# A change to a kernel

A Trainium2 kernel in raw Bass. Each change is traced through the code before it is run; then its result is given, and at the end why.

## The inputs

From the reference program:

~~~python
kernel_name = 'mk_gnn_resnorm_d4_gnn_r16_e4ee1d'
~~~

The reference program's inputs, by name, type and shape:

~~~text
x: float32 [6250, 64]
src: int32 [200000]
dst: int32 [200000]
edge_attr_16: float32 [200000, 16]
edge_attr_8: float32 [200000, 8]
edge_weight: float32 [200000]
L0_gnn_W_rad1: float32 [8, 64]
L0_gnn_b_rad1: float32 [64]
L0_gnn_W_rad2: float32 [64, 64]
L0_gnn_b_rad2: float32 [64]
L0_gnn_W_sph1: float32 [16, 64]
L0_gnn_b_sph1: float32 [64]
L0_gnn_W_sph2: float32 [64, 64]
L0_gnn_b_sph2: float32 [64]
L0_gnn_Wq: float32 [64, 64]
L0_gnn_Wk: float32 [64, 64]
L0_gnn_Wv: float32 [64, 64]
L2_gnn_W1: float32 [32, 68]
L2_gnn_b1: float32 [32]
L2_gnn_W2: float32 [6, 32]
L2_gnn_b2: float32 [6]
L3_gnn_W1: float32 [64, 64]
L3_gnn_b1: float32 [64]
L3_gnn_W2: float32 [64, 64]
L3_gnn_b2: float32 [64]
~~~

## The kernel

This version passes the check below. Parts that the changes do not touch are left out, as marked.

~~~python
import concourse.bass as bass
from concourse import mybir
from contextlib import ExitStack, nullcontext
import numpy as np
F32, BF16, I32, I16, U8 = mybir.dt.float32, mybir.dt.bfloat16, mybir.dt.int32, mybir.dt.int16, mybir.dt.uint8
ALU, ACT, AX = mybir.AluOpType, mybir.ActivationFunctionType, mybir.AxisListType
N_NODES, D = 6250, 64
N_EDGES = 200000
# ... lines 9 to 22 stand in the diff
    made = {}
    def __init__(self, nc):
# ... lines 25 to 41 left out
def by_rows(eng, to, of, landed):
    for rows in (slice(0, MOST), slice(MOST, NL)):
        eng.dma_start(to[rows], of[rows]).then_inc(landed, 16)
ZERO_DMAS = 2 * NB
ZERO_EARLY = 72
ZERO_BY_ACT = 86
def fill_zeros(eng, sorted_rows, zeros, zeroed, begin, end):
# ... lines 49 to 70 stand in the diff
        ps_o = [pb(f"ps_o{u}", [128, 512]) for u in two]
        cols_in, rows_in, tables_in, step = sem("cols_in"), sem("rows_in"), sem("tables_in"), sem("step")
        cols_read, rows_ready, rows_out = sem("cols_read"), sem("rows_ready"), sem("rows_out")
# ... lines 74 to 76 left out
        with nc.Block() as blk:
            @blk.gpsimd
            def _(pool):
                pool.memset(zeros[:], 0.0).then_inc(zeros_made, 1)
            @blk.scalar
            def _(act):
                act.wait_ge(zeros_made, 1)
# ... lines 84 to 106 stand in the diff
                    b, e = groups[i]
                    pe.wait_ge(turned_sb, i + 1)
# ... lines 109 to 128 left out
            def _(dve):
                n = [0]
                def link(ins):
                    n[0] += 1
                    ins.then_inc(step, 1)
                    dve.wait_ge(step, n[0])
# ... lines 135 to 155 left out
                def parts(to, whole):
                    left = rest.rearrange("p (b d) -> p b d", d=whole.shape[2])
                    link(dve.tensor_copy(to[:, :, 0, :], whole))
# ... lines 159 to 165 stand in the diff
                places(1, block_s, True)
                link(dve.tensor_scalar(tbl[:, :, 1], lane, 1.0, None, ALU.add))
                link(dve.tensor_copy(tbl[:, :, 5], node))
                link(dve.tensor_copy(tbl[:, :, 2], weight))
# ... lines 170 to 181 stand in the diff
                dve.scalar_tensor_tensor(key16, block_d, float(NB), block_s, ALU.mult, ALU.add).then_inc(rows_ready, 1)
                dve.wait_ge(rows_ready, 1)
                dve.wait_ge(kept, NB // 2)
                half = NB // 2
# ... lines 186 to 192 stand in the diff
        sb = lambda name, shape, dt: ctx.enter_context(nc.sbuf_tensor(f"sort_{name}", shape, dt))
# ... lines 194 to 234 stand in the diff
        ps_m = [pb(f"ps_m{u}", [128, 512]) for u in two]
        ps_f = pb("ps_f", [128, 512])
        const_in, made = sem("const_in"), sem("made")
        loaded = [sem(f"loaded{u}") for u in two]
# ... lines 239 to 242 left out
        padded, taken = sem.of_pool_dma("padded"), sem("taken")
        H = G // 2
        N_CONST = 16 * 12
# ... lines 246 to 271 stand in the diff
                        sp.wait_ge(rows_read, 2 * it + (u + 1))
# ... lines 273 to 279 stand in the diff
                for u in two:
                    pool.memset(rows[u][:], 0.0)
                pool.memset(one_cols[:], 1.0)
                pool.memset(so_far[:], 0.0)
                pool.memset(count[0][:], 0.0)
                pool.memset(ones[:], 1.0).then_inc(made, 1)
                pool.wait_ge(zeroed, 16 * ZERO_DMAS)
                with pool.Fori(0, NG // 2) as it:
                    for u in two:
                        pool.wait_ge(rows_ready, 2 * it + (u + 1))
                        pool.sem_inc(taken, 1)
                        for j in range(G):
                            pool.indirect_dma_start(
                                out=sorted_rows, out_offset=bass.IndirectOffsetOnAxis(row_at[u][:, j:j + 1], 0),
                                in_=rows[u][:, j, :], in_offset=None,
                                bounds_check=N_SLOTS + SPILL_ROWS - 1, oob_is_err=False).then_inc(stored[u], 16)
                pool.wait_ge(rows_ready, NG + 1)
# ... lines 297 to 303 stand in the diff
                pool.wait_ge(padded, 32)
            @blk.scalar
            def _(act):
                fill_zeros(act, sorted_rows, zeros, zeroed, ZERO_EARLY, ZERO_BY_ACT)
                act.wait_ge(const_in, N_CONST)
                def group(n, first):
                    u = 1 if first == 1 else n[1]
                    n = n[0]
                    for j in range(G):
                        if j in (1, 3):
                            h = j // 2
# ... lines 315 to 321 stand in the diff
                group((0, 0), 0)
                group((1, 1), 1)
# ... lines 324 to 327 left out
            def _(pe):
# ... lines 329 to 332 left out
                def group(n, it, u, first):
                    pe.wait_ge(loaded[u], 64 * it + 64)
# ... lines 335 to 348 stand in the diff
                        nc.tensor.matmul(ps_c[0:NB, 0:NB], hot_d[u][:, j, :], hot_s[u][:, j, :], start=False,
                                         stop=True, skip_group_check=True).then_inc(counted, 1)
# ... lines 351 to 353 left out
                            prefixes(n)
                        if j == H:
# ... lines 356 to 370 stand in the diff
                with pe.Fori(1, NG // 2) as it:
                    for u in two:
# ... lines 373 to 375 left out
            def _(dve):
# ... lines 377 to 380 left out
                def group_hots(g, it, u, first):
                    g_is_0 = isinstance(g, int) and g == 0
                    dve.wait_ge(loaded[u], 64 * it + 64)
                    if not first:
                        dve.wait_ge(mixed, g - 1)
                    dve.tensor_copy(grp[u][:, :, 0:8], tbl[:, bass.ds(g * G, G), :]).then_inc(step, 1)
                    dve.wait_ge(step, 1 if g_is_0 else STEPS * g - (STEPS - 2))
                    dve.scalar_tensor_tensor(grp[u][:, :, 8], grp[u][:, :, 6], float(NB), grp[u][:, :, 7],
# ... lines 389 to 397 stand in the diff
                    ins.then_inc(step, 1)
                    dve.wait_ge(step, value)
                STEPS = 12
                def places(g, it, u, done):
                    at = STEPS * g + 2 if done else STEPS * g + 1
                    k = [0]
                    def nxt(ins):
# ... lines 405 to 417 stand in the diff
                    dve.tensor_scalar(spills[:], rank[:], float(CAP), None, ALU.is_ge).then_inc(flagged, 1)
# ... lines 419 to 430 stand in the diff
                    nxt(dve.tensor_tensor(spill_row[:], spill_ps[:, 0, :], spill_ps[:, 1, :], ALU.subtract))
                    nxt(dve.tensor_tensor(spill_row[:], spill_row[:], upto[:], ALU.add))
                    nxt(dve.scalar_tensor_tensor(spill_row[:], spill_row[:], float(N_SLOTS), slot_row[:],
                                                 ALU.add, ALU.subtract))
                    nxt(dve.tensor_tensor(spill_row[:], spill_row[:], spills[:], ALU.mult))
                    dve.tensor_tensor(row_at[u][:], spill_row[:], slot_row[:], ALU.add).then_inc(rows_ready, 1)
# ... lines 437 to 444 left out
                    places(2 * it, it, 0, 1)
                places(NG - 1, NG // 2 - 1, 1, 0)
                at = STEPS * NG
                dve.tensor_scalar(pad_f[:, 0:1], lane_col[:], so_far[:, 0:1], float(N_SLOTS), ALU.add, ALU.add)
                link(dve.tensor_scalar(pad_f[:, 1:2], lane_col[:], so_far[:, 0:1], float(N_SLOTS + TE), ALU.add, ALU.add),
                     at + 1)
                dve.tensor_copy(pad_at[:], pad_f[:]).then_inc(rows_ready, 1)
                dve.wait_ge(rows_ready, NG + 1)
                dve.tensor_scalar(pad_f[:, 0:1], so_far[:], 1.0 / TE, -0.496, ALU.mult, ALU.add)
# ... lines 454 to 461 stand in the diff
        pb = lambda name, shape: ctx.enter_context(nc.psum_tensor(f"{tag}_{name}", shape, F32))
        sem = ctx.enter_context(Semaphores(nc))
        two = range(2)
# ... lines 465 to 470 left out
        with nc.Block() as blk:
# ... lines 472 to 485 left out
            def _(pe):
                pe.sem_inc(kept, 2)
                with pe.Fori(0, NB // 2) as it:
                    for u in two:
                        pe.wait_ge(staged, 2 * it + (u + 1))
                        pe.sem_inc(taken, 1)
                        nc.tensor.transpose(ps_t[u][0:D, 0:NL], block[u][:], ident[0:NL, 0:NL]).then_inc(turned, 1)
# ... lines 493 to 507 left out
S_LOAD = 2 * Q_LOAD
# ... lines 509 to 513 left out
def build_graph(nc, sorted_rows, q_parts, kv_parts, iota1, ident16, node_sums, w_all, hot_rows, src_rows, counts,
# ... lines 515 to 517 left out
    with ExitStack() as ctx:
        sb = lambda name, shape, dt: ctx.enter_context(nc.sbuf_tensor(f"graph_{name}", shape, dt))
        pb = lambda name, shape, dt=F32: ctx.enter_context(nc.psum_tensor(f"graph_{name}", shape, dt))
        sem = ctx.enter_context(Semaphores(nc))
        two = range(2)
        edges = [sb(f"edges{b}", [128, 2, S_LOAD, ROW], F32) for b in two]
        lanes = [sb(f"lanes{b}", [128, 2, 2, S_LOAD], BF16) for b in two]
# ... lines 525 to 539 left out
        loaded = [sem(f"loaded{b}") for b in two]
# ... lines 541 to 553 left out
        class Quad:
# ... lines 555 to 566 left out
            def rows(self):
# ... lines 568 to 572 left out
            def src(self):
                h = self.load % (QUADS // Q_LOAD)
                return slice(h * S_LOAD, (h + 1) * S_LOAD)
        with nc.Block() as blk:
# ... lines 577 to 684 left out
            def _(pe):
# ... lines 686 to 695 left out
                def count(x):
                    for v in two:
                        if x.it is not None or x.g >= 1:
                            pe.wait_ge(counts_sb, 2 * x.n + (v - 1))
                        for t in two:
                            dst, src = (hot[x.b][:, e, t, x.j, :, v] for e in two)
# ... lines 702 to 755 left out
            def _(dve):
# ... lines 757 to 795 left out
                def message(x):
# ... lines 797 to 799 left out
                    dve.tensor_tensor(parts[x.g % RING][:, :, 0:D].rearrange("p b (a c) -> p b a c", c=8),
                                      ps_kv[x.g % 2][:, :, D:2 * D].rearrange("p b (a c) -> p b a c", c=8),
                                      alpha[:].rearrange("p (b a) -> p b a", b=4).unsqueeze(3)
                                      .to_broadcast([128, 4, 8, 8]), ALU.mult).then_inc(msgs, 1)
# ... lines 804 to 809 left out
                dve.tensor_copy(iota2[:], iota1[:].unsqueeze(2).to_broadcast([128, 128, 2])).then_inc(iota_made, 1)
# ... lines 811 to 835 left out
YB = NB + 1
def spill_messages(nc, io, sorted_rows, qkv_rows, y_rows, y_sb, n_spilled, ident):
    YW = D + 2
    with ExitStack() as ctx:
        sb = lambda name, shape, dt: ctx.enter_context(nc.sbuf_tensor(f"spill_{name}", shape, dt))
        pb = lambda name, shape, dt=F32: ctx.enter_context(nc.psum_tensor(f"spill_{name}", shape, dt))
        sem = ctx.enter_context(Semaphores(nc))
        edges = sb("edges", [TE, ROW], F32)
        before = sb("before", [TE, TE], F32)
        lane_col = sb("lane_col", [TE, 1], F32)
        zeros = sb("zeros", [TE, YB * YW], F32)
        dst_at, src_at, to = sb("dst_at", [TE, 1], I32), sb("src_at", [TE, 1], I32), sb("to", [TE, 1], I32)
        of_dst, of_src = sb("of_dst", [TE, 3 * D], F32), sb("of_src", [TE, 3 * D], F32)
        same, earlier = sb("same", [TE, TE], F32), sb("earlier", [TE, TE], F32)
# ... lines 850 to 854 left out
        const, cleared, loaded, ids = (sem(n) for n in ("const", "cleared", "loaded", "ids"))
        row_ids, matched, summed, ready = (sem(n) for n in ("row_ids", "matched", "summed", "ready"))
        rows, added = sem.of_pool_dma("spill_rows"), sem.of_pool_dma("spill_added")
        step, taken, y_in = sem("step"), sem("taken"), sem("y_in")
# ... lines 859 to 865 stand in the diff
                by_rows(sp, y_rows.rearrange("(p b) c -> p (b c)", b=YB), zeros, const)
                with sp.Fori(0, n) as t:
                    sp.wait_ge(added, 16 * t)
                    sp.sem_inc(taken, 1)
                    sp.dma_start(edges[:], sorted_rows[bass.ds(N_SLOTS + t * TE, TE), :]).then_inc(loaded, 16)
                sp.wait_ge(added, 16 * n)
                sp.sem_inc(taken, 1)
                by_rows(sp, y_sb, y_rows[0:N_NODES, :].rearrange("(p b) c -> p (b c)", b=NB), y_in)
# ... lines 874 to 880 stand in the diff
                    pool.wait_ge(ids, t + 1)
                    pool.sem_inc(taken, 1)
                    pool.indirect_dma_start(out=of_dst[:], out_offset=None, in_=qkv_rows,
                                            in_offset=bass.IndirectOffsetOnAxis(dst_at[:, 0:1], 0)).then_inc(rows, 16)
                    pool.indirect_dma_start(out=of_src[:], out_offset=None, in_=qkv_rows,
                                            in_offset=bass.IndirectOffsetOnAxis(src_at[:, 0:1], 0)).then_inc(rows, 16)
                    pool.wait_ge(ready, t + 1)
                    pool.sem_inc(taken, 1)
                    pool.indirect_dma_start(out=y_rows, out_offset=bass.IndirectOffsetOnAxis(to[:, 0:1], 0),
                                            in_=total[:], in_offset=None, compute_op=ALU.add).then_inc(added, 16)
# ... lines 891 to 897 stand in the diff
                                     ident[0:TE, 0:TE], start=True, stop=True).then_inc(row_ids, 1)
                    pe.wait_ge(matched, t + 1)
# ... lines 900 to 906 stand in the diff
                    def link(ins):
                        k[0] += 1
                        ins.then_inc(step, 1)
                        dve.wait_ge(step, t * 9 + k[0])
                    dve.wait_ge(loaded, 16 * t + 16)
# ... lines 912 to 921 left out
                    dve.wait_ge(rows, 32 * t + 32)
# ... lines 923 to 955 left out
def layer_norm(nc, tag, x, add, scale, tmp, out=None, out_rows=None):
    with ExitStack() as ctx:
        sb = lambda name, shape, dt: ctx.enter_context(nc.sbuf_tensor(f"{tag}_{name}", shape, dt))
# ... lines 959 to 967 left out
                def link(ins):
                    n[0] += 1
                    ins.then_inc(step, 1)
                    dve.wait_ge(step, n[0])
# ... lines 972 to 991 left out
class Chain:
    def __init__(self, eng, sem, k, size):
        self.eng, self.sem, self.k, self.size, self.n = eng, sem, k, size, 0
    def __call__(self, ins):
        self.n += 1
        ins.then_inc(self.sem, 1)
        self.eng.wait_ge(self.sem, self.k * self.size + self.n if self.size else self.n)
# ... lines 999 to 1008 left out
LOADS = ((0, 20), (20, 50))
class Spilled:
    ZB = 3
    def __init__(self, nc, ctx, sem, tag, io, sorted_rows, rows, y_rows, n_pairs, ident, gather, scatter, factor,
                 start_rows=None):
        sb = lambda name, shape, dt: ctx.enter_context(nc.sbuf_tensor(f"{tag}_{name}", shape, dt))
        self.nc, self.io, self.sorted_rows, self.rows, self.y_rows, self.ident = nc, io, sorted_rows, rows, y_rows, ident
        self.n_pairs, self.gather, self.scatter, self.factor = n_pairs, gather, scatter, factor
        self.start_rows = start_rows
        self.edges = sb("edges", [TE, 2, ROW], F32)
        self.before, self.lane_col = sb("before", [TE, TE], F32), sb("lane_col", [TE, 1], F32)
        self.zeros = sb("zeros", [TE, YB // self.ZB * D if start_rows is None else D], F32)
        self.from_at, self.to = sb("from_at", [TE, 2], I32), sb("to", [TE, 2], I32)
        self.of_node = sb("of_node", [TE, 2, D], F32)
        self.same, self.earlier = sb("same", [TE, 2, TE], F32), sb("earlier", [TE, 2, TE], F32)
# ... lines 1024 to 1027 left out
            sem(n) for n in ("const", "cleared", "ids", "row_ids", "matched", "summed", "ready", "spill_step", "taken"))
        self.table = sem("table")
# ... lines 1030 to 1036 stand in the diff
    def write_table(self, eng, xs):
        by_rows(eng, self.rows.rearrange("(p b) d -> p (b d)", b=NB), xs[:].rearrange("p b d -> p (b d)"), self.table)
    def clear(self, pool, first):
        if first:
            pool.memset(self.zeros[:], 0.0).then_inc(self.cleared, 1)
            pool.wait_ge(self.cleared, 1)
        pool.dma_start(self.y_rows.rearrange("(p z b) c -> p z (b c)", z=self.ZB, b=YB // self.ZB),
                       self.zeros[:].unsqueeze(1).to_broadcast([TE, self.ZB, YB // self.ZB * D])).then_inc(self.zeroed, 16)
    def begin(self, pool, y_sb, made):
        pool.memset(self.zeros[:], 0.0).then_inc(self.cleared, 1)
        pool.wait_ge(self.cleared, 1)
        pool.dma_start(self.y_rows[N_NODES:N_NODES + TE, :], self.zeros[:]).then_inc(self.zeroed, 16)
        pool.wait_ge(made, 1)
        for to in (self.y_rows[0:N_NODES, :], self.start_rows):
            pool.dma_start(to.rearrange("(p b) c -> p (b c)", b=NB), y_sb[:].rearrange("p b d -> p (b d)"))\
                .then_inc(self.zeroed, 16)
    def begin_again(self, pool):
        pool.dma_start(self.y_rows[0:N_NODES, :].rearrange("(p b) c -> p (b c)", b=NB),
                       self.start_rows.rearrange("(p b) c -> p (b c)", b=NB)).then_inc(self.zeroed, 16)
    def on_pool(self, pool, k, n, y_sb):
        pool.wait_ge(self.table, 32 * k + 32)
        pool.wait_ge(self.zeroed, 16 * k + (16 if self.start_rows is None else 48))
        with pool.Fori(0, n) as t:
# ... lines 1060 to 1067 left out
            for i in range(2):
                pool.indirect_dma_start(out=self.of_node[:, i, :], out_offset=None, in_=self.rows,
                                        in_offset=bass.IndirectOffsetOnAxis(self.from_at[:, i:i + 1], 0))\
# ... lines 1071 to 1101 left out
            def link(ins):
                i[0] += 1
                ins.then_inc(self.step, 1)
                dve.wait_ge(self.step, m * STEPS + i[0])
# ... lines 1106 to 1143 left out
def spread(nc, tag, n_passes, matrix, gather, scatter, io, sorted_rows, rows, y_rows, n_pairs,
# ... lines 1145 to 1151 left out
    with ExitStack() as ctx:
        sb = lambda name, shape, dt: ctx.enter_context(nc.sbuf_tensor(f"{tag}_{name}", shape, dt))
        pb = lambda name, shape, dt=F32: ctx.enter_context(nc.psum_tensor(f"{tag}_{name}", shape, dt))
        sem = ctx.enter_context(Semaphores(nc))
        two = range(2)
# ... lines 1157 to 1160 left out
        loaded = [[sem(f"mat_loaded{u}{h}") for h in two] for u in two]
# ... lines 1162 to 1264 left out
                    def link(ins):
                        i[0] += 1
                        ins.then_inc(step, 1)
                        dve.wait_ge(step, at + i[0])
# ... lines 1269 to 1309 left out
def smooth(nc, io, sorted_rows, rows, y_rows, n_pairs, ident, ident16, x, out, dinv, xs, parts, y_sb, w_all, hot_rows,
# ... lines 1311 to 1320 left out
    with ExitStack() as ctx:
        sb = lambda name, shape, dt: ctx.enter_context(nc.sbuf_tensor(f"smooth_{name}", shape, dt))
        pb = lambda name, shape, dt=F32: ctx.enter_context(nc.psum_tensor(f"smooth_{name}", shape, dt))
        sem = ctx.enter_context(Semaphores(nc))
        two = range(2)
        hot = [[sb(f"hot{u}{i}", [128, (b - a) // 2, 128, 2], BF16) for i, (a, b) in enumerate(LOADS)] for u in two]
        src = [[sb(f"src{u}{i}", [128, b - a, 128], HOT) for i, (a, b) in enumerate(LOADS)] for u in two]
# ... lines 1328 to 1542 left out
                    def link(ins):
                        i[0] += 1
                        ins.then_inc(step, 1)
                        dve.wait_ge(step, at + i[0])
# ... lines 1547 to 1641 left out
def coefficients(nc, io, x, tmp, coeff):
    P, HD2 = 6, 32
    M = N_NODES * D
    with ExitStack() as ctx:
        sb = lambda name, shape, dt=F32: ctx.enter_context(nc.sbuf_tensor(f"coeff_{name}", shape, dt))
        pb = lambda name, shape: ctx.enter_context(nc.psum_tensor(f"coeff_{name}", shape, F32))
        sem = ctx.enter_context(Semaphores(nc))
        w1, w1t, w2t = sb("w1", [HD2, D + 4]), sb("w1t", [D, HD2]), sb("w2t", [HD2, P])
        b1, b2, ones = sb("b1", [HD2, 1]), sb("b2", [NL, P]), sb("ones", [NL, NL])
        by_feature, whole, mean, sq = sb("by_feature", [NL, D]), sb("whole", [NL, 1]), sb("mean", [NL, 1]), sb("sq", [NL, 1])
        feature_mean, stats, prod = sb("feature_mean", [D, 1]), sb("stats", [HD2, 4]), sb("prod", [HD2, 4])
        h, top, e, total = sb("h", [HD2, 1]), sb("top", [NL, 1]), sb("e", [NL, P]), sb("total", [NL, 1])
        ps_f, ps_m, ps_v, ps_h = (pb(n, [128, 512]) for n in ("ps_f", "ps_m", "ps_v", "ps_h"))
        ps_c = pb("ps_c", [128, 512])
        loaded, step, product, acted, cleared = (sem(n) for n in ("loaded", "step", "product", "acted", "cleared"))
# ... lines 1657 to 1721 left out
        sb = lambda name, shape, dt: ctx.enter_context(nc.sbuf_tensor(f"poly_{name}", shape, dt))
# ... lines 1723 to 1777 left out
def load_layer3(nc, io, w, bias):
    with ExitStack() as ctx:
        loaded = ctx.enter_context(Semaphores(nc))("w3_loaded")
        with nc.Block() as blk:
            @blk.sync
            def _(sp):
                for i in range(2):
                    sp.dma_start(w[i][:], io[f"L3_gnn_W{i + 1}"]).then_inc(loaded, 16)
                    sp.dma_start(bias[i][:], io[f"L3_gnn_b{i + 1}"].rearrange("(a n) -> a n", a=1)
                                 .to_broadcast([NL, D])).then_inc(loaded, 16)
# ... lines 1788 to 1795 stand in the diff
    src_rows = dram("src_rows", [NB, 128, NB, 128], HOT)
    counts = dram("counts", [NB, 128, NB, 128], U8)
    counts_t = dram("counts_t", [NB, 128, NB, 128], U8)
    Semaphores.made = {}
    with ExitStack() as ctx:
        sb = lambda name, shape, dt, c=ctx: c.enter_context(nc.sbuf_tensor(name, shape, dt))
        n_spilled = sb("n_spilled", [TE, 1], I32)
        n_pairs = sb("n_pairs", [TE, 1], I32)
        x = sb("x", [NL, NB, D], F32)
        ident = sb("ident", [128, 128], F32)
        ident16 = sb("ident16", [128, 128], BF16)
        iota1 = sb("iota1", [128, 128], BF16)
# ... lines 1808 to 1824 stand in the diff
            y0_rows = dram("y0_rows", [NL * YB, D + 2], F32)
            y0 = sb("y0", [NL, NB * (D + 2)], F32, graph)
            spill_messages(nc, io, sorted_rows, qkv_rows, y0_rows, y0[:], n_spilled, ident)
# ... lines 1828 to 1839 left out
        rows = dram("rows", [N_NODES, D], F32)
# ... lines 1841 to 1860 left out
def kernel(**inputs):
    import numpy as np
# ... lines 1863 to 1869 stand in the diff
    a["L2_gnn_W1_t"], a["L2_gnn_W2_t"] = (np.ascontiguousarray(a[n].T) for n in ("L2_gnn_W1", "L2_gnn_W2"))
    a["iota"] = np.tile(np.arange(128, dtype=np.float32), (128, 1))
    a["lanes"] = np.arange(128, dtype=np.float32).reshape(128, 1)
# ... lines 1873 to 1876 left out
    io = {n: nc.dram_tensor(f"in_{n}", v.shape, mybir.dt.from_np(v.dtype), kind="ExternalInput").ap()
          for n, v in a.items()}
# ... lines 1879 to 1882 left out
~~~

## The check

Each version is built for the chip and then run in the instruction-level simulator with its race detector on. The run must end, and the outputs must be finite and agree with the reference within bounds. A version can fail by a data race, a semaphore race, a deadlock, NaN or inf, wrong values, a read of memory that it has not written, or a refusal by the build. The simulator fills memory that was never written with NaN and refuses most reads of bytes that still belong to an earlier tile.

## Change 1, to the kernel above

~~~diff
--- before.py
+++ after.py
@@ -9,14 +9,16 @@
 NB = 50
 NL = N_NODES // NB
 TE = 125
-NT = N_EDGES // TE
+ST = 128
 G = 8
+NT = -(-N_EDGES // (ST * 2 * G)) * 2 * G
 NG = NT // G
+N_PADDED = NT * ST
 CAP = 128
 ROW = 70
 DST_LANE, SRC_LANE, W, ONE, DST, SRC = 64, 65, 66, 67, 68, 69
 N_SLOTS = NB * CAP * NB
-SPILL_ROWS = N_EDGES + 384
+SPILL_ROWS = N_PADDED + 384
 HID = 64
 HOT = BF16
 class Semaphores:
@@ -49,22 +51,23 @@
     view = sorted_rows[0:N_SLOTS, :].rearrange("(k b) c -> k (b c)", b=NB // 2)
     for b in range(begin, end):
         eng.dma_start(view[b * CAP:(b + 1) * CAP, :], zeros[:]).then_inc(zeroed, 16)
-def front(nc, io, tbl, key_rows, block_rows, sorted_rows, zeros, zeroed, x, ident, ident16, iota1, w_qkv, qkv, q_parts,
-          kv_parts, qkv_rows, node_sums):
+def front(nc, io, tbl, key_rows, block_rows, sorted_rows, zeros, zeroed, x, ident, ident16, iota1, w_qkv, qkv, q_whole,
+          kv_whole, qkv_rows, node_sums):
     QUAD = 4
     with ExitStack() as ctx:
         sb = lambda name, shape, dt: ctx.enter_context(nc.sbuf_tensor(f"front_{name}", shape, dt))
         pb = lambda name, shape: ctx.enter_context(nc.psum_tensor(f"front_{name}", shape, F32))
         sem = ctx.enter_context(Semaphores(nc))
         two = range(2)
-        under_kv = kv_parts[:].rearrange("p b i d -> p (b i d)").bitcast(F32)
-        under_q = q_parts[:].rearrange("p b i d -> p (b i d)").bitcast(F32)
+        under_kv = kv_whole[:].rearrange("p b i d -> p (b i d)").bitcast(F32)
+        under_q = q_whole[:].rearrange("p b i d -> p (b i d)").bitcast(F32)
         ends = under_kv[:, 0:2 * NT].bitcast(I32).rearrange("p (e t) -> p e t", e=2)
         node, lane, block_d, block_s = (under_kv[:, i * NT:(i + 1) * NT] for i in range(2, 6))
         weight = under_q[:, 0:NT]
         key16 = under_q[:, NT:NT + NT // 2].bitcast(I16)
         block16 = under_q[:, 2 * NT:2 * NT + NT // 2].bitcast(BF16)
         rest = node_sums[:].rearrange("p b c -> p (b c)")[:, 0:NB * D]
+        q_parts, kv_parts = q_whole[0:NL], kv_whole[0:NL]
         iota_f = sb("iota_f", [128, 128], F32)
         xt = [sb(f"xt{u}", [D, QUAD * NL], F32) for u in two]
         ps_t = [pb(f"ps_t{u}", [128, 512]) for u in two]
@@ -84,23 +87,23 @@
                 fill_zeros(act, sorted_rows, zeros, zeroed, 0, ZERO_EARLY)
             @blk.sync
             def _(sp):
-                by_rows(sp, ends[:, 0, :], io["dst_cols"], cols_in)
-                by_rows(sp, ends[:, 1, :], io["src_cols"], cols_in)
-                by_rows(sp, weight, io["weight_cols"], cols_in)
+                sp.dma_start(ends[:, 0, :], io["dst_cols"]).then_inc(cols_in, 16)
+                sp.dma_start(ends[:, 1, :], io["src_cols"]).then_inc(cols_in, 16)
+                sp.dma_start(weight, io["weight_cols"]).then_inc(cols_in, 16)
                 by_rows(sp, x[:], io["x"].rearrange("(p b) d -> p b d", b=NB), tables_in)
                 for i, name in enumerate(("Wq", "Wk", "Wv")):
                     sp.dma_start(w_qkv[:, i * D:(i + 1) * D], io[name]).then_inc(tables_in, 16)
                 sp.dma_start(ident[:], io["ident"]).then_inc(tables_in, 16)
                 sp.dma_start(iota_f[:], io["iota"]).then_inc(tables_in, 16)
                 sp.wait_ge(cols_read, 2)
-                by_rows(sp, ends[:, 0, :], io["dst"].rearrange("(q c) -> q c", q=NL), rows_in)
-                by_rows(sp, ends[:, 1, :], io["src"].rearrange("(q c) -> q c", q=NL), rows_in)
+                sp.dma_start(ends[:, 0, :], io["dst"].rearrange("(q c) -> q c", q=ST)).then_inc(rows_in, 16)
+                sp.dma_start(ends[:, 1, :], io["src"].rearrange("(q c) -> q c", q=ST)).then_inc(rows_in, 16)
                 sp.wait_ge(kept, NB // 2)
                 by_rows(sp, qkv_rows.rearrange("(p b) d -> p (b d)", b=NB), qkv[:].rearrange("p b d -> p (b d)"), rows_out)
                 sp.wait_ge(rows_ready, 1)
-                by_rows(sp, key_rows.rearrange("(q c) -> q c", q=NL), key16, rows_out)
-                by_rows(sp, block_rows.rearrange("(q c) -> q c", q=NL), block16, rows_out)
-                sp.wait_ge(rows_out, 96)
+                sp.dma_start(key_rows.rearrange("(q c) -> q c", q=ST), key16).then_inc(rows_out, 16)
+                sp.dma_start(block_rows.rearrange("(q c) -> q c", q=ST), block16).then_inc(rows_out, 16)
+                sp.wait_ge(rows_out, 64)
             @blk.tensor
             def _(pe):
                 def products(i):
@@ -159,7 +162,7 @@
                     link(dve.tensor_tensor(left, whole, to[:, :, 0, :], ALU.subtract))
                     link(dve.tensor_copy(to[:, :, 1, :], left))
                     link(dve.tensor_tensor(to[:, :, 2, :], left, to[:, :, 1, :], ALU.subtract))
-                dve.wait_ge(cols_in, 96)
+                dve.wait_ge(cols_in, 48)
                 places(0, block_d, True)
                 link(dve.tensor_scalar(tbl[:, :, 0], lane, 1.0, None, ALU.add))
                 link(dve.tensor_copy(tbl[:, :, 4], node))
@@ -170,12 +173,16 @@
                 link(dve.tensor_scalar(tbl[:, :, 3], weight, 0.0, 1.0, ALU.mult, ALU.add))
                 link(dve.tensor_copy(tbl[:, :, 6], block_d))
                 link(dve.tensor_copy(tbl[:, :, 7], block_s))
+                full, part = N_EDGES // ST, N_EDGES % ST
+                for columns in (slice(0, 2), slice(3, 4)):
+                    dve.memset(tbl[part:ST, full:full + 1, columns], 0.0)
+                    link(dve.memset(tbl[:, full + 1:NT, columns], 0.0))
                 dve.wait_ge(tables_in, 112)
                 for i in range(len(groups) + 1):
                     keep(i)
                 dve.tensor_scalar(iota1[:], iota_f[:], 1.0, None, ALU.add)
                 dve.tensor_copy(ident16[:], ident[:])
-                dve.wait_ge(rows_in, 64)
+                dve.wait_ge(rows_in, 32)
                 places(0, block_d, False)
                 places(1, block_s, False)
                 link(dve.tensor_copy(block16, block_d))
@@ -186,7 +193,7 @@
                 for h in two:
                     at = slice(h * half, (h + 1) * half)
                     parts(kv_parts[:, at], qkv[:, at, D:3 * D])
-                dve.wait_ge(rows_out, 96)
+                dve.wait_ge(rows_out, 64)
                 parts(q_parts, qkv[:, :, 0:D])
 def sort_edges(nc, io, tbl, key_rows, block_rows, sorted_rows, zeros, zeroed, n_spilled, n_pairs):
     with ExitStack() as ctx:
@@ -194,41 +201,41 @@
         pb = lambda name, shape: ctx.enter_context(nc.psum_tensor(f"sort_{name}", shape, F32))
         sem = ctx.enter_context(Semaphores(nc))
         two = range(2)
-        iota_blocks = sb("iota_blocks", [TE, NB], F32)
-        tri = sb("tri", [TE, 2, TE], F32)
-        before = sb("before", [TE, 2, TE], BF16)
-        ones = sb("ones", [TE, TE], BF16)
+        iota_blocks = sb("iota_blocks", [ST, NB], F32)
+        tri = sb("tri", [ST, 2, ST], F32)
+        before = sb("before", [ST, 2, ST], BF16)
+        ones = sb("ones", [ST, ST], BF16)
         w1 = sb("w1", [24, 128], F32)
         b1 = sb("b1", [128, 1], F32)
         w2 = sb("w2", [128, D], F32)
-        b2 = sb("b2", [TE, 3, D], F32)
-        key_row = [sb(f"key_row{u}", [TE, G * TE], I16) for u in two]
-        block_row = [sb(f"block_row{u}", [NB, G * TE], BF16) for u in two]
-        attrs = [sb(f"attrs{u}", [24, G * TE], F32) for u in two]
-        grp = [sb(f"grp{u}", [TE, G, 10], F32) for u in two]
-        hot_d = [sb(f"hot_d{u}", [TE, G, NB], BF16) for u in two]
-        hot_s = [sb(f"hot_s{u}", [TE, G, NB], BF16) for u in two]
-        hot_dt = [sb(f"hot_dt{u}", [NB, G * TE], BF16) for u in two]
-        hidden = [sb(f"hidden{u}", [128, G * TE], F32) for u in two]
+        b2 = sb("b2", [ST, 3, D], F32)
+        key_row = [sb(f"key_row{u}", [ST, G * ST], I16) for u in two]
+        block_row = [sb(f"block_row{u}", [NB, G * ST], BF16) for u in two]
+        attrs = [sb(f"attrs{u}", [24, G * ST], F32) for u in two]
+        grp = [sb(f"grp{u}", [ST, G, 10], F32) for u in two]
+        hot_d = [sb(f"hot_d{u}", [ST, G, NB], BF16) for u in two]
+        hot_s = [sb(f"hot_s{u}", [ST, G, NB], BF16) for u in two]
+        hot_dt = [sb(f"hot_dt{u}", [NB, G * ST], BF16) for u in two]
+        hidden = [sb(f"hidden{u}", [128, G * ST], F32) for u in two]
         count = [sb(f"count{u}", [NB, NB], BF16) for u in two]
-        same = sb("same", [TE, G, TE], BF16)
-        picked = sb("picked", [TE, G, NB], F32)
-        rank_in = sb("rank_in", [TE, G], F32)
-        base = sb("base", [TE, G], F32)
-        rank = sb("rank", [TE, G], F32)
-        slot_row = sb("slot_row", [TE, G], F32)
-        spills = sb("spills", [TE, G], BF16)
-        spill_ps = sb("spill_ps", [TE, 2, G], F32)
-        one_cols = sb("one_cols", [TE, G], F32)
-        upto = sb("upto", [TE, G], F32)
-        spill_row = sb("spill_row", [TE, G], F32)
-        so_far = sb("so_far", [TE, 1], F32)
-        biased = sb("biased", [TE, G, D], F32)
-        rows = [sb(f"rows{u}", [TE, G, ROW], F32) for u in two]
-        row_at = [sb(f"row_at{u}", [TE, G], I32) for u in two]
-        pad_f = sb("pad_f", [TE, 2], F32)
-        pad_at = sb("pad_at", [TE, 2], I32)
-        lane_col = sb("lane_col", [TE, 1], F32)
+        same = sb("same", [ST, G, ST], BF16)
+        picked = sb("picked", [ST, G, NB], F32)
+        rank_in = sb("rank_in", [ST, G], F32)
+        base = sb("base", [ST, G], F32)
+        rank = sb("rank", [ST, G], F32)
+        slot_row = sb("slot_row", [ST, G], F32)
+        spills = sb("spills", [ST, G], BF16)
+        spill_ps = sb("spill_ps", [ST, 2, G], F32)
+        one_cols = sb("one_cols", [ST, G], F32)
+        upto = sb("upto", [ST, G], F32)
+        spill_row = sb("spill_row", [ST, G], F32)
+        so_far = sb("so_far", [ST, 1], F32)
+        biased = sb("biased", [ST, G, D], F32)
+        rows = [sb(f"rows{u}", [ST, G, ROW], F32) for u in two]
+        row_at = [sb(f"row_at{u}", [ST, G], I32) for u in two]
+        pad_f = sb("pad_f", [ST, 2], F32)
+        pad_at = sb("pad_at", [ST, 2], I32)
+        lane_col = sb("lane_col", [ST, 1], F32)
         ps_h = [pb(f"ps_h{i}", [128, 512]) for i in two]
         ps_c = pb("ps_c", [128, 512])
         ps_r = [pb(f"ps_r{u}", [128, 512]) for u in two]
@@ -246,26 +253,26 @@
         with nc.Block() as blk:
             @blk.sync
             def _(sp):
-                for dst, src in ((iota_blocks[:], io["iota"][0:TE, 0:NB]), (lane_col[:], io["lanes"][0:TE, :]),
-                                 (tri[:, 0, :], io["tri"][0:TE, 0:TE]), (tri[:, 1, :], io["tri_t"][0:TE, 0:TE]),
+                for dst, src in ((iota_blocks[:], io["iota"][0:ST, 0:NB]), (lane_col[:], io["lanes"][0:ST, :]),
+                                 (tri[:, 0, :], io["tri"][0:ST, 0:ST]), (tri[:, 1, :], io["tri_t"][0:ST, 0:ST]),
                                  (b1[0:HID, :], io["b_sph1"].rearrange("(p a) -> p a", a=1)),
                                  (b1[HID:128, :], io["b_rad1"].rearrange("(p a) -> p a", a=1)),
                                  (w2[0:HID, :], io["W_sph2"]), (w2[HID:128, :], io["W_rad2"]),
-                                 (b2[:, 0, :], io["b_sph2"].rearrange("(a n) -> a n", a=1).to_broadcast([TE, D])),
-                                 (b2[:, 1, :], io["b_rad2"].rearrange("(a n) -> a n", a=1).to_broadcast([TE, D]))):
+                                 (b2[:, 0, :], io["b_sph2"].rearrange("(a n) -> a n", a=1).to_broadcast([ST, D])),
+                                 (b2[:, 1, :], io["b_rad2"].rearrange("(a n) -> a n", a=1).to_broadcast([ST, D]))):
                     sp.dma_start(dst, src).then_inc(const_in, 16)
                 sp.wait_ge(made, 1)
                 sp.dma_start(w1[0:16, 0:HID], io["W_sph1"]).then_inc(const_in, 16)
                 sp.dma_start(w1[16:24, HID:128], io["W_rad1"]).then_inc(const_in, 16)
                 def loads(u, edges):
                     sp.dma_start(key_row[u][:], key_rows[edges].rearrange("(a n) -> a n", a=1)
-                                 .to_broadcast([TE, G * TE])).then_inc(loaded[u], 16)
+                                 .to_broadcast([ST, G * ST])).then_inc(loaded[u], 16)
                     sp.dma_start(block_row[u][:], block_rows[edges].rearrange("(a n) -> a n", a=1)
-                                 .to_broadcast([NB, G * TE])).then_inc(loaded[u], 16)
+                                 .to_broadcast([NB, G * ST])).then_inc(loaded[u], 16)
                     sp.dma_start(attrs[u][0:16, :], io["attr16_t"][:, edges]).then_inc(loaded[u], 16)
                     sp.dma_start(attrs[u][16:24, :], io["attr8_t"][:, edges]).then_inc(loaded[u], 16)
                 for u in two:
-                    loads(u, slice(u * G * TE, (u + 1) * G * TE))
+                    loads(u, slice(u * G * ST, (u + 1) * G * ST))
                 fill_zeros(sp, sorted_rows, zeros, zeroed, ZERO_BY_ACT, ZERO_DMAS)
                 with sp.Fori(0, NG // 2 - 1) as it:
                     for u in two:
@@ -273,7 +280,7 @@
                         sp.sem_inc(taken, 1)
                         sp.wait_ge(hidden_ps, 4 * it + (2 * u + 2))
                         sp.sem_inc(taken, 1)
-                        loads(u, bass.ds((2 * it + (2 + u)) * (G * TE), G * TE))
+                        loads(u, bass.ds((2 * it + (2 + u)) * (G * ST), G * ST))
             @blk.gpsimd
             def _(pool):
                 pool.memset(w1[:], 0.0).then_inc(made, 1)
@@ -297,7 +304,7 @@
                 for i in two:
                     pool.indirect_dma_start(
                         out=sorted_rows, out_offset=bass.IndirectOffsetOnAxis(pad_at[:, i:i + 1], 0),
-                        in_=zeros[0:TE, 0:ROW], in_offset=None,
+                        in_=zeros[0:ST, 0:ROW], in_offset=None,
                         bounds_check=N_SLOTS + SPILL_ROWS - 1, oob_is_err=False).then_inc(padded, 16)
                 for u in two:
                     pool.wait_ge(stored[u], 16 * G * (NG // 2))
@@ -315,7 +322,7 @@
                             act.wait_ge(hidden_ps, 2 * n + (h + 1))
                             if h == 0 and first is None:
                                 act.wait_ge(mixed, n - 1)
-                            act.activation(hidden[u][:, h * H * TE:(h + 1) * H * TE], ps_h[h][:, 0:H * TE],
+                            act.activation(hidden[u][:, h * H * ST:(h + 1) * H * ST], ps_h[h][:, 0:H * ST],
                                            ACT.Silu, bias=b1[:, 0:1]).then_inc(silu, 1)
                         act.wait_ge(counted, n * G + (j + 1))
                         act.activation(count[(j + 1) % 2][:], ps_c[0:NB, 0:NB], ACT.Copy).then_inc(snapped, 1)
@@ -335,14 +342,14 @@
                     def hidden_layer(h):
                         if first != 0:
                             pe.wait_ge(silu, 2 * n + (h - 1))
-                        nc.tensor.matmul(ps_h[h][:, 0:H * TE], w1[:], attrs[u][:, h * H * TE:(h + 1) * H * TE],
+                        nc.tensor.matmul(ps_h[h][:, 0:H * ST], w1[:], attrs[u][:, h * H * ST:(h + 1) * H * ST],
                                          start=True, stop=True).then_inc(hidden_ps, 1)
                     hidden_layer(0)
                     pe.wait_ge(hots, n + 1)
                     for j in range(G):
                         if not (first == 0 and j == 0):
                             pe.wait_ge(snapped, n * G + j)
-                        last = nc.tensor.matmul(ps_r[u][0:TE, j * NB:(j + 1) * NB], hot_dt[u][:, j * TE:(j + 1) * TE],
+                        last = nc.tensor.matmul(ps_r[u][0:ST, j * NB:(j + 1) * NB], hot_dt[u][:, j * ST:(j + 1) * ST],
                                                 count[j % 2][:], start=True, stop=True, skip_group_check=True)
                         if j == G - 1:
                             last.then_inc(based, 1)
@@ -356,15 +363,15 @@
                             pe.wait_ge(silu, 2 * n + 2)
                         if j >= H:
                             for t in (2 * (j - H), 2 * (j - H) + 1):
-                                last = nc.tensor.matmul(ps_m[u][0:TE, t * D:(t + 1) * D],
-                                                        hidden[u][:, t * TE:(t + 1) * TE], w2[:], start=True,
+                                last = nc.tensor.matmul(ps_m[u][0:ST, t * D:(t + 1) * D],
+                                                        hidden[u][:, t * ST:(t + 1) * ST], w2[:], start=True,
                                                         stop=True, skip_group_check=True)
                     last.then_inc(mixed, 1)
                 def prefixes(n):
                     pe.wait_ge(flagged, n)
-                    nc.tensor.matmul(ps_f[0:TE, 0:G], before[:, 1, :], spills[:], start=True, stop=True,
+                    nc.tensor.matmul(ps_f[0:ST, 0:G], before[:, 1, :], spills[:], start=True, stop=True,
                                      skip_group_check=True)
-                    nc.tensor.matmul(ps_f[0:TE, G:2 * G], ones[:], spills[:], start=True, stop=True,
+                    nc.tensor.matmul(ps_f[0:ST, G:2 * G], ones[:], spills[:], start=True, stop=True,
                                      skip_group_check=True).then_inc(prefixed, 1)
                 group(0, 0, 0, 0)
                 group(1, 0, 1, 1)
@@ -389,9 +396,9 @@
                                              ALU.mult, ALU.add)
                     dve.scalar_tensor_tensor(grp[u][:, :, 9], grp[u][:, :, 6], float(NB * CAP), grp[u][:, :, 7],
                                              ALU.mult, ALU.add)
-                    iota3 = iota_blocks[:].unsqueeze(1).to_broadcast([TE, G, NB])
-                    dve.tensor_tensor(hot_d[u][:], iota3, grp[u][:, :, 6:7].to_broadcast([TE, G, NB]), ALU.is_equal)
-                    dve.tensor_tensor(hot_s[u][:], iota3, grp[u][:, :, 7:8].to_broadcast([TE, G, NB]), ALU.is_equal)
+                    iota3 = iota_blocks[:].unsqueeze(1).to_broadcast([ST, G, NB])
+                    dve.tensor_tensor(hot_d[u][:], iota3, grp[u][:, :, 6:7].to_broadcast([ST, G, NB]), ALU.is_equal)
+                    dve.tensor_tensor(hot_s[u][:], iota3, grp[u][:, :, 7:8].to_broadcast([ST, G, NB]), ALU.is_equal)
                     dve.tensor_scalar(hot_dt[u][:], block_row[u][:], lane_col[0:NB, 0:1], None,
                                       ALU.is_equal).then_inc(hots, 1)
                 def link(ins, value):
@@ -405,13 +412,13 @@
                         k[0] += 1
                         link(ins, at + k[0])
                     for j in range(G):
-                        last = dve.scalar_tensor_tensor(same[:, j, :], key_row[u][:, j * TE:(j + 1) * TE],
+                        last = dve.scalar_tensor_tensor(same[:, j, :], key_row[u][:, j * ST:(j + 1) * ST],
                                                         grp[u][:, j, 8:9], before[:, 0, :], ALU.is_equal, ALU.mult,
                                                         accum_out=rank_in[:, j:j + 1])
                     last.then_inc(rows_read, 1)
                     dve.wait_ge(rows_read, g + 1)
                     dve.wait_ge(based, g + 1)
-                    nxt(dve.tensor_tensor(picked[:], ps_r[u][0:TE, 0:G * NB].rearrange("p (g b) -> p g b", g=G),
+                    nxt(dve.tensor_tensor(picked[:], ps_r[u][0:ST, 0:G * NB].rearrange("p (g b) -> p g b", g=G),
                                           hot_s[u][:], ALU.mult))
                     nxt(dve.tensor_reduce(base[:], picked[:], AX.X, ALU.add))
                     nxt(dve.tensor_tensor(rank[:], rank_in[:], base[:], ALU.add))
@@ -419,12 +426,12 @@
                     nxt(dve.scalar_tensor_tensor(slot_row[:], rank[:], float(NB), grp[u][:, :, 9], ALU.mult, ALU.add))
                     dve.wait_ge(mixed, g + 1)
                     dve.wait_ge(stored[u], 16 * G * it)
-                    nxt(dve.tensor_tensor(biased[:], ps_m[u][0:TE, :].rearrange("p (g d) -> p g d", g=G),
-                                          b2[:, 2:3, :].to_broadcast([TE, G, D]), ALU.add))
-                    dve.tensor_tensor(rows[u][:, :, 0:D], biased[:], grp[u][:, :, 2:3].to_broadcast([TE, G, D]), ALU.mult)
+                    nxt(dve.tensor_tensor(biased[:], ps_m[u][0:ST, :].rearrange("p (g d) -> p g d", g=G),
+                                          b2[:, 2:3, :].to_broadcast([ST, G, D]), ALU.add))
+                    dve.tensor_tensor(rows[u][:, :, 0:D], biased[:], grp[u][:, :, 2:3].to_broadcast([ST, G, D]), ALU.mult)
                     dve.tensor_copy(rows[u][:, :, D:ROW], grp[u][:, :, 0:6])
                     dve.wait_ge(prefixed, g + 1)
-                    nxt(dve.tensor_copy(spill_ps[:], ps_f[0:TE, 0:2 * G].rearrange("p (a g) -> p a g", a=2)))
+                    nxt(dve.tensor_copy(spill_ps[:], ps_f[0:ST, 0:2 * G].rearrange("p (a g) -> p a g", a=2)))
                     nxt(dve.tensor_tensor_scan(upto[:], one_cols[:], spill_ps[:, 1, :], so_far[:, 0:1],
                                                ALU.mult, ALU.add))
                     dve.tensor_copy(so_far[:], upto[:, G - 1:G])
@@ -454,8 +461,8 @@
                 link(dve.tensor_scalar(pad_f[:, 1:2], so_far[:], 0.5 / TE, -0.498, ALU.mult, ALU.add), at + 2)
                 link(dve.tensor_scalar(pad_f[:], pad_f[:], 12582912.0, None, ALU.add), at + 3)
                 link(dve.tensor_scalar(pad_f[:], pad_f[:], 12582911.0, None, ALU.subtract), at + 4)
-                dve.tensor_copy(n_spilled[:], pad_f[:, 0:1])
-                dve.tensor_copy(n_pairs[:], pad_f[:, 1:2])
+                dve.tensor_copy(n_spilled[:], pad_f[0:TE, 0:1])
+                dve.tensor_copy(n_pairs[:], pad_f[0:TE, 1:2])
 def project(nc, tag, x, weights, out, ident, n_out):
     with ExitStack() as ctx:
         sb = lambda name, shape, dt: ctx.enter_context(nc.sbuf_tensor(f"{tag}_{name}", shape, dt))
@@ -859,7 +866,7 @@
         with nc.Block() as blk:
             @blk.sync
             def _(sp):
-                n = sp.value_load(n_spilled[0:1, 0:1], min_val=1, max_val=NT + 1)
+                n = sp.value_load(n_spilled[0:1, 0:1], min_val=1, max_val=N_PADDED // TE + 1)
                 sp.dma_start(before[:], io["tri"][0:TE, 0:TE]).then_inc(const, 16)
                 sp.dma_start(lane_col[:], io["lanes"][0:TE, :]).then_inc(const, 16)
                 sp.wait_ge(cleared, 1)
@@ -874,7 +881,7 @@
                 sp.wait_ge(y_in, 32)
             @blk.gpsimd
             def _(pool):
-                n = pool.value_load(n_spilled[0:1, 0:1], min_val=1, max_val=NT + 1)
+                n = pool.value_load(n_spilled[0:1, 0:1], min_val=1, max_val=N_PADDED // TE + 1)
                 pool.memset(zeros[:], 0.0).then_inc(cleared, 1)
                 pool.wait_ge(const, 64)
                 with pool.Fori(0, n) as t:
@@ -891,7 +898,7 @@
                     pool.wait_ge(added, 16 * t + 16)
             @blk.tensor
             def _(pe):
-                n = pe.value_load(n_spilled[0:1, 0:1], min_val=1, max_val=NT + 1)
+                n = pe.value_load(n_spilled[0:1, 0:1], min_val=1, max_val=N_PADDED // TE + 1)
                 with pe.Fori(0, n) as t:
                     pe.wait_ge(loaded, 16 * t + 16)
                     nc.tensor.matmul(ps_id[0:TE, 0:TE], edges[:, DST:DST + 1].to_broadcast([TE, TE]),
@@ -900,7 +907,7 @@
                     nc.tensor.matmul(ps_sum[0:TE, 0:YW], same[:], msg[:], start=True, stop=True).then_inc(summed, 1)
             @blk.vector
             def _(dve):
-                n = dve.value_load(n_spilled[0:1, 0:1], min_val=1, max_val=NT + 1)
+                n = dve.value_load(n_spilled[0:1, 0:1], min_val=1, max_val=N_PADDED // TE + 1)
                 dve.wait_ge(const, 64)
                 with dve.Fori(0, n) as t:
                     k = [0]
@@ -1030,7 +1037,7 @@
         self.zeroed, self.got, self.fetched, self.added, self.y_in = (
             sem.of_pool_dma(f"{tag}_{n}") for n in ("zeroed", "got", "fetched", "added", "y_in"))
     def count(self, eng):
-        return eng.value_load(self.n_pairs[0:1, 0:1], min_val=1, max_val=N_EDGES // (2 * TE) + 1)
+        return eng.value_load(self.n_pairs[0:1, 0:1], min_val=1, max_val=N_PADDED // (2 * TE) + 1)
     def load_consts(self, sp):
         sp.dma_start(self.before[:], self.io["tri"][0:TE, 0:TE]).then_inc(self.const, 16)
         sp.dma_start(self.lane_col[:], self.io["lanes"][0:TE, :]).then_inc(self.const, 16)
@@ -1788,8 +1795,8 @@
                 sp.wait_ge(loaded, 64)
 def build(nc, io, out):
     dram = lambda name, shape, dt: nc.dram_tensor(name, shape, dt, kind="Internal").ap()
-    key_rows = dram("key_rows", [N_EDGES], I16)
-    block_rows = dram("block_rows", [N_EDGES], BF16)
+    key_rows = dram("key_rows", [N_PADDED], I16)
+    block_rows = dram("block_rows", [N_PADDED], BF16)
     sorted_rows = dram("sorted_rows", [N_SLOTS + SPILL_ROWS, ROW], F32)
     qkv_rows = dram("qkv_rows", [N_NODES, 3 * D], F32)
     hot_rows = dram("hot_rows", [NB, 128, NB, 128], BF16)
@@ -1808,17 +1815,18 @@
         node_sums = sb("node_sums", [NL, NB, D + 2], F32)
         w_all = sb("w_all", [128, NB, NB], F32)
         with ExitStack() as graph:
-            q_parts = sb("q_parts", [NL, NB, 3, D], BF16, graph)
-            kv_parts = sb("kv_parts", [NL, NB, 3, 2 * D], BF16, graph)
+            q_whole = sb("q_whole", [128, NB, 3, D], BF16, graph)
+            kv_whole = sb("kv_whole", [128, NB, 3, 2 * D], BF16, graph)
+            q_parts, kv_parts = q_whole[0:NL], kv_whole[0:NL]
             with ExitStack() as sorting:
                 zeroed = sorting.enter_context(Semaphores(nc))("zeroed")
                 zeros = sb("zeros", [128, NB // 2 * ROW], F32, sorting)
-                tbl = sb("tbl", [NL, NT, 8], F32, sorting)
+                tbl = sb("tbl", [ST, NT, 8], F32, sorting)
                 with ExitStack() as projecting:
                     w_qkv = sb("w_qkv", [D, 3 * D], F32, projecting)
                     qkv = sb("qkv", [NL, NB, 3 * D], F32, projecting)
                     front(nc, io, tbl, key_rows, block_rows, sorted_rows, zeros, zeroed, x, ident, ident16, iota1, w_qkv,
-                          qkv, q_parts, kv_parts, qkv_rows, node_sums)
+                          qkv, q_whole, kv_whole, qkv_rows, node_sums)
                 sort_edges(nc, io, tbl, key_rows, block_rows, sorted_rows, zeros, zeroed, n_spilled, n_pairs)
             build_graph(nc, sorted_rows, q_parts, kv_parts, iota1, ident16, node_sums, w_all, hot_rows, src_rows, counts,
                         counts_t)
@@ -1863,7 +1871,12 @@
     import concourse.bacc as bacc
     from concourse.bass_utils import run_bass_kernel_spmd
     a = {k.replace("L0_gnn_", ""): np.ascontiguousarray(v) for k, v in inputs.items()}
-    cols = lambda v: np.ascontiguousarray(v.reshape(NT, TE).T)
+    pad = np.arange(N_PADDED - N_EDGES, dtype=np.int32)
+    a["dst"] = np.concatenate([a["dst"], (pad // NB % NB).astype(a["dst"].dtype)])
+    a["src"] = np.concatenate([a["src"], (pad % NB).astype(a["src"].dtype)])
+    for name in ("edge_weight", "edge_attr_16", "edge_attr_8"):
+        a[name] = np.concatenate([a[name], np.zeros((N_PADDED - N_EDGES,) + a[name].shape[1:], a[name].dtype)])
+    cols = lambda v: np.ascontiguousarray(v.reshape(NT, ST).T)
     a["dst_cols"], a["src_cols"], a["weight_cols"] = cols(a["dst"]), cols(a["src"]), cols(a.pop("edge_weight"))
     a["attr16_t"] = np.ascontiguousarray(a.pop("edge_attr_16").T)
     a["attr8_t"] = np.ascontiguousarray(a.pop("edge_attr_8").T)
~~~

### Trace

1. Hunks in order.
- Constants: `ST = 128`, NT, NG, `N_PADDED`, `SPILL_ROWS`.
- `front` signature: `q_whole`/`kv_whole` of 128 partitions, with `q_parts`/`kv_parts` as their first NL rows.
- `front` sync: single DMAs in place of `by_rows` on `cols_in`, `rows_in`, `rows_out`.
- `front` vector: waits 48, 32, 64, and two pairs of memsets on `tbl`.
- `sort_edges`: tiles, constants, loads, activations and matmuls go from TE to ST; `zeros[0:ST, 0:ROW]` feeds the pad scatters; `n_spilled`/`n_pairs` copy from `pad_f[0:TE]`.
- Spill loops: new `max_val`.
- `build`: `key_rows`, `block_rows`, `tbl` and the two whole tensors.
- Host: padding of dst, src, weight and attributes.

2. Counts. 200000 / 2048 rounds up to 98, so NT = 1568, NG = 196, N_PADDED = 200704, with 704 padding edges. In pool, loop trips are NG//2 = 98. In sync, `Fori(0, 97)` at it = 96, u = 1 loads group 2*96+3 = 195, whose edges end at 196*1024 = 200704. That is exactly the length of `key_rows`. The peeled last group is `places(195, 97, 1, 0)`. Scatter completion is 16*8*98 = 12544 on each `stored[u]`, matching `16 * G * (NG // 2)`.

3. Do the views in `front` fit? `kv_whole` has 50*3*128*2 = 38400 bytes per partition, or 9600 words; 6*1568 = 9408 are used. `q_whole` has 4800 words; 3*1568 = 4704 at most are used. `rest` stays at 125 partitions. The printed user is `parts`, on the NL-row views, with 25*128 = 3200 or 50*64 = 3200 columns, so shapes match. The body of `places` in `front` is left out.

4. Semaphores in `front`. `cols_in`: three DMAs, 48, waited as 48. `rows_in`: two, 32, waited as 32. `rows_out`: `by_rows` of `qkv_rows` gives 32, and key and block give 32 more, so 64, waited at both places. `tables_in`: 2+3+1+1 DMAs, 112, unchanged. Each wait takes the full total, so no partial completion can satisfy it.

5. Does the layout keep edge order? `dst_cols[p,t] = v[t*128+p]`, while the row form puts edge q*1568+c at partition q and is written back the same way, so `key_rows` is in natural order. Group g takes edges g*1024 onward, tile j the next 128: both forms name the same edge.

6. The memsets. `full` = 1562, `part` = 64; `tbl[64:128, 1562:1563, columns]` starts at partition 64 and covers 64 partitions. The linked one covers columns 1563 to 1567. Fields 0, 1 and 3 were last written by linked instructions, each followed by its `step` wait, so the overwrite is ordered. The two memsets of a pair are disjoint. Field 2 is already zero through the host weight. First reads of `tbl` by the group copies come in the next block.

7. What do padding edges do? Lane fields are 0, and `iota1` is 1 to 128, so they match no lane. Their node ids are 0 to 49, with pairs (pad//50, pad%50) all distinct for 704 pads; keys stay below 2500 and fit int16. At worst one extra rank per pair goes to the spill area, with features zero, W zero and ONE zero. Only values that zero rows already have reach the sums, apart from valid node ids. The masking lines of the spill path are left out.

8. Operands in `sort_edges`. `ps_h[h][:, 0:512]` is 512 fp32, exactly one 2 KiB bank. `ps_r` uses 400 columns and `ps_m` 512. Contraction over 128 partitions is legal. `io["lanes"]` and `io["iota"]` have 128 rows; the making of `tri` is left out. Space: the paired tiles grow by 96+96+192+96+192 = 672 bytes, `same`, `tri`, `before` and `ones` by about 90, while `tbl` shrinks by 1024. No growth in total.

9. Bounds of the spill area. The worst `so_far` is 200704, and the last pad row is `so_far`+125+127 = `so_far`+252, inside `SPILL_ROWS` = N_PADDED+384. Consumers read at most about 250 rows past `so_far`, all written. `max_val` becomes 1606 and 803; both cover the trips.

10. Are the two pad scatters still disjoint? The printed lines that compute them are unchanged: `pad_f[:, 0:1]` is `lane_col` + `so_far` + N_SLOTS, `pad_f[:, 1:2]` the same with `N_SLOTS + TE`. `lane_col` is now `[ST, 1]`, holding 0 to 127. With `so_far` = s, scatter 0 writes spill rows s to s+127 and scatter 1 writes s+125 to s+252. Formerly these were s to s+124 and s+125 to s+249. Rows s+125, s+126 and s+127 are now written by both.

11. Does anything order those two? The loop is `for i in two: pool.indirect_dma_start(... pad_at[:, i:i + 1] ...).then_inc(padded, 16)`, and the only wait on `padded` is `pool.wait_ge(padded, 32)` after both. The Trainium skill's DMA page states that two DMAs through one engine or queue are not ordered in their writes; only the completion semaphore orders them. Both write zeros, so the values cannot differ, but the accesses are unordered writes to the same DRAM bytes. The bounds check does not drop those rows, as they are in range.

12. Do the group scatters meet the pads? Their spill rows are below s and their slot rows below N_SLOTS, so they stay disjoint although the full count of `stored` is waited for only afterwards. Many scatters into `sorted_rows` are in flight in the version that passes, so whole-tensor overlap on this queue cannot be what is reported. Whether overlap of exact rows on one queue is reported is not shown by the code.

13. Weighing. Counts, layout, space, padding values and bounds close. The single open fault is the three-row overlap of the pad scatters. It occurs on every run whatever `so_far` is, and no wait separates the writes. The forecast is a data race on `sorted_rows` at the end of `sort_edges`. The main doubt is whether the detector resolves indirect rows within one queue; if it does not, the equal zero values would let the version pass.

Verdict before the run: it fails with a data race (chance of passing: 47 in 100).

### Result

The version failed with a data race.

~~~text
RaceCondition: Single-core race (core 0)
WRITE(sorted_rows) without proper synchronization with prior op WRITE(sorted_rows) that updates padded to 16, but this WRITE only waited on padded >= 0. Both are SDMA packets (numbered per (queue, engine) ring, over the whole run, in the order their producers registered them): prior is packet #1568 on SWDGE queue 0 (qPoolDynamic) engine 15; current is packet #1569 on SWDGE queue 0 (qPoolDynamic) engine 0: different SDMA engines of one queue, and nothing but a waited semaphore orders packets across engines. Remedy: wait the earlier DMA's semaphore before issuing the later one, or keep every pac [cut]
Prior Instruction I-696 :  PL DMACopy out=[dt.float32@sorted_rows_set:[[70, 521088], [1, 70]]] in=[dt.float32@zeros_set:[[1750, 128], [1, 70]], dt.int32@sort_pad_at_set:[[2, 128], [1, 1]], R[Pool_val_521087_694]] queue=qPoolDynamic mode=Copy oob_is_err=False cce_op=AluOpType.bypass single_packet=False ant_dge_precooked=False  update:S[padded]+=16
Current Instruction I-699 :  PL DMACopy out=[dt.float32@sorted_rows_set:[[70, 521088], [1, 70]]] in=[dt.float32@zeros_set:[[1750, 128], [1, 70]], dt.int32@sort_pad_at_set+1:[[2, 128], [1, 1]], R[Pool_val_521087_697]] queue=qPoolDynamic mode=Copy oob_is_err=False cce_op=AluOpType.bypass single_packet=False ant_dge_precooked=False  update:S[padded]+=16
~~~

## Trying a fix

Step 10 found the three-row overlap and step 11 the missing wait. I-696 and I-699 are the scatters through `pad_at` columns 0 and 1; the current one waited on `padded >= 0`, with packets on engines 15 and 0. The bases must differ by ST. The remedy text is cut.

~~~diff
--- before.py
+++ after.py
@@ -454,5 +454,5 @@
                 at = STEPS * NG
                 dve.tensor_scalar(pad_f[:, 0:1], lane_col[:], so_far[:, 0:1], float(N_SLOTS), ALU.add, ALU.add)
-                link(dve.tensor_scalar(pad_f[:, 1:2], lane_col[:], so_far[:, 0:1], float(N_SLOTS + TE), ALU.add, ALU.add),
+                link(dve.tensor_scalar(pad_f[:, 1:2], lane_col[:], so_far[:, 0:1], float(N_SLOTS + ST), ALU.add, ALU.add),
                      at + 1)
                 dve.tensor_copy(pad_at[:], pad_f[:]).then_inc(rows_ready, 1)
~~~

The scatters now write spill rows s to s+127 and s+128 to s+255, so they share none, and all rows that consumers read stay covered. The top row is at most N_PADDED+255, inside N_PADDED+384, and every sum is exact in fp32. No semaphore count or tile size changes. The remaining risk is a second fault in a later stage that the race hid, perhaps in the left-out masking of padding edges. Chance of passing: 84 in 100.

The patched version passed the check.

The run confirms that the changed offset removes the race and that no second fault shows in the simulator; the patched version was not run on a chip. The patch cures the overlap, adds no wait and gives up no part of the change. "The bases must differ by ST" is too strong: with both scatters kept to TE lanes, the old offset would also do. By the ordering rule, so would a wait for `padded` to reach 16 between the two scatters.

## Why change 1 failed

Only a waited completion semaphore orders writes across DMA engines, by the message and the Trainium skill's page on DMA. Before the change the ranges needed no such order: with 125 lanes each, s+124 was followed by s+125, s being `so_far`.

On a chip both scatters copy zeros from `zeros[0:ST, 0:ROW]`, so either order leaves zeros in the shared rows: by the code, only the checker objects.

The trace in hindsight. The forecast was right. Steps 10 and 11 decided it, and both hold. The result settles the doubt left in steps 12 and 13: the detector does report overlapping indirect writes within one SWDGE queue, on different engines, even when the values are equal. The patched version, which differs from the failing one only in the offset, also bears out that the counts, layout and padding traced elsewhere do not fail the check. Steps 3, 7 and 8 noted left-out lines (the body of `places` in `front`, the spill masking, the making of `tri`), so step 13's statement that layout and padding values close went further than the printed lines; only the patched version bears it out.

To carry over. When a change widens the lane count of back-to-back scatters, recompute each scatter's target rows and check that the rows stay disjoint, or wait for the first scatter before issuing the second, since without a wait on the first scatter's semaphore or an explicit drain between them their writes are unordered even if both write zeros.
